# First full version: gated cross-attention in raw engine programs, with split float32r projections, a software pipeline over 16 batches and double-buffered scores

A Trainium2 kernel in raw Bass, reviewed for correctness before it was run.

## The reference

~~~python
import numpy as np
import jax
import jax.numpy as jnp
def _softmax(x, axis=-1):
    return jax.nn.softmax(x, axis=axis)
def _gelu(x):
    return jax.nn.gelu(x, approximate=True)
def _silu(x):
    return jax.nn.silu(x)
def _sigmoid(x):
    return jax.nn.sigmoid(x)
def _layernorm(x, axis=-1, eps=1e-05):
    m = jnp.mean(x, axis=axis, keepdims=True)
    v = jnp.var(x, axis=axis, keepdims=True)
    return (x - m) / jnp.sqrt(v + eps)
def _scatter_add(tgt, idx, src, axis=0):
    return tgt.at[idx].add(src)
def _segment_sum(src, seg, n):
    return jax.ops.segment_sum(src, seg, n)
kernel_name = 'mk_xattn_seq_d1_seqx_r4_7878ed'
def setup_inputs(seed: int=0):
    np.random.seed(seed)
    _w = jnp.asarray
    def _rec_inputs():
        import jax
        import jax.numpy as jnp
        _rk = jax.random.key(seed)
        x = -0.0003929 + 0.9999 * jax.random.normal(jax.random.fold_in(_rk, 1), (16, 100, 512), jnp.float32)
        _lenS = 100 - jax.random.randint(jax.random.fold_in(_rk, 7), (16,), 0, max(1, 100 // 4) + 1, jnp.int32)
        _lenS2 = 361 - jax.random.randint(jax.random.fold_in(_rk, 8), (16,), 0, max(1, 361 // 4) + 1, jnp.int32)
        _ctx_2048P = jax.random.normal(jax.random.fold_in(_rk, 11), (16, 16, 512), jnp.float32)
        _ctx_2048c = jax.random.dirichlet(jax.random.fold_in(_rk, 511), 0.3 * jnp.ones((16,), jnp.float32), (16, 361))
        _ctx_2048t = jnp.einsum('bsk,bkd->bsd', _ctx_2048c, _ctx_2048P)
        _ctx_2048t = _ctx_2048t * jax.lax.rsqrt(jnp.mean(jnp.square(_ctx_2048t)) + 1e-12) * 0.953939
        ctx_2048 = -8.57375e-05 + 0.999917 * (_ctx_2048t + 0.3 * jax.random.normal(jax.random.fold_in(_rk, 611), (16, 361, 512), jnp.float32))
        _validS = jnp.arange(100)[None, :] < _lenS[:, None]
        _validS2 = jnp.arange(361)[None, :] < _lenS2[:, None]
        _causal = jnp.tril(jnp.ones((100, 100), dtype=bool))
        mask_BxS2_bf1 = jnp.ones((16, 361), dtype=bool)
        return (x, ctx_2048, mask_BxS2_bf1)
    x, ctx_2048, mask_BxS2_bf1 = _rec_inputs()
    def _L0_xattn_setup():
        import jax, jax.numpy as jnp
        import numpy as np
        HIDDEN = 512
        HEADS = 16
        HEAD_DIM = HIDDEN // HEADS
        LN_EPS = 1e-05
        GATE_INIT = 0.5
        def _layer_norm(x, gamma, beta):
            mu = jnp.mean(x, axis=-1, keepdims=True)
            var = jnp.mean(jnp.square(x - mu), axis=-1, keepdims=True)
            return (x - mu) * jax.lax.rsqrt(var + LN_EPS) * gamma + beta
        key = jax.random.key(seed)
        ks = jax.random.split(key, 8)
        B, T_TEXT, T_AUDIO = (4, 512, 375)
        s = 0.02
        return {'hidden_states': jax.random.normal(ks[0], (B, T_TEXT, HIDDEN), jnp.float32), 'audio_kv': jax.random.normal(ks[1], (B, T_AUDIO, HIDDEN), jnp.float32), 'audio_attention_mask': jnp.ones((B, T_AUDIO), dtype=bool), 'Wq': jax.random.normal(ks[2], (HIDDEN, HIDDEN), jnp.float32) * s, 'Wk': jax.random.normal(ks[3], (HIDDEN, HIDDEN), jnp.float32) * s, 'Wv': jax.random.normal(ks[4], (HIDDEN, HIDDEN), jnp.float32) * s, 'Wo': jax.random.normal(ks[5], (HIDDEN, HIDDEN), jnp.float32) * s, 'ln_gamma': jnp.ones((HIDDEN,), jnp.float32), 'ln_beta': jnp.zeros((HIDDEN,), jnp.float32), 'gate': jnp.array([GATE_INIT], jnp.float32)}
    _L0_xattn_all = _L0_xattn_setup()
    _L0_xattn_in = {k: v for k, v in _L0_xattn_all.items() if k in ('Wq', 'Wk', 'Wv', 'Wo', 'ln_gamma', 'ln_beta', 'gate')}
    del _L0_xattn_all
    return {'x': x, 'ctx_2048': ctx_2048, 'mask_BxS2_bf1': mask_BxS2_bf1, 'L0_xattn_Wq': _L0_xattn_in['Wq'], 'L0_xattn_Wk': _L0_xattn_in['Wk'], 'L0_xattn_Wv': _L0_xattn_in['Wv'], 'L0_xattn_Wo': _L0_xattn_in['Wo'], 'L0_xattn_ln_gamma': _L0_xattn_in['ln_gamma'], 'L0_xattn_ln_beta': _L0_xattn_in['ln_beta'], 'L0_xattn_gate': _L0_xattn_in['gate']}
def reference(x, ctx_2048, mask_BxS2_bf1, L0_xattn_Wq, L0_xattn_Wk, L0_xattn_Wv, L0_xattn_Wo, L0_xattn_ln_gamma, L0_xattn_ln_beta, L0_xattn_gate):
    import jax
    import jax.numpy as jnp
    def _L0_xattn_ref(hidden_states, audio_kv, audio_attention_mask, Wq, Wk, Wv, Wo, ln_gamma, ln_beta, gate):
        import jax, jax.numpy as jnp
        import numpy as np
        HIDDEN = 512
        HEADS = 16
        HEAD_DIM = HIDDEN // HEADS
        LN_EPS = 1e-05
        GATE_INIT = 0.5
        def _layer_norm(x, gamma, beta):
            mu = jnp.mean(x, axis=-1, keepdims=True)
            var = jnp.mean(jnp.square(x - mu), axis=-1, keepdims=True)
            return (x - mu) * jax.lax.rsqrt(var + LN_EPS) * gamma + beta
        B, Tt, D = hidden_states.shape
        Ta = audio_kv.shape[1]
        scale = HEAD_DIM ** (-0.5)
        a = _layer_norm(audio_kv, ln_gamma, ln_beta)
        Q = (hidden_states @ Wq.T).reshape(B, Tt, HEADS, HEAD_DIM).transpose(0, 2, 1, 3)
        K = (a @ Wk.T).reshape(B, Ta, HEADS, HEAD_DIM).transpose(0, 2, 1, 3)
        V = (a @ Wv.T).reshape(B, Ta, HEADS, HEAD_DIM).transpose(0, 2, 1, 3)
        scores = jnp.einsum('bhtd,bhsd->bhts', Q, K) * scale
        mask = audio_attention_mask[:, None, None, :]
        scores = jnp.where(mask, scores, jnp.float32(-jnp.inf))
        attn = jax.nn.softmax(scores, axis=-1)
        out = jnp.einsum('bhts,bhsd->bhtd', attn, V)
        out = out.transpose(0, 2, 1, 3).reshape(B, Tt, D)
        out = out @ Wo.T
        return hidden_states + jnp.tanh(gate) * out
    x = _L0_xattn_ref(x, ctx_2048, mask_BxS2_bf1, L0_xattn_Wq, L0_xattn_Wk, L0_xattn_Wv, L0_xattn_Wo, L0_xattn_ln_gamma, L0_xattn_ln_beta, L0_xattn_gate)
    return x
_drawn_inputs = setup_inputs
def setup_inputs(seed=0):
    import zlib
    import numpy as np
    out = dict(_drawn_inputs(seed))
    spreads = {'L0_xattn_ln_gamma': (1.0, 0.6), 'L0_xattn_ln_beta': (0.0, 0.8)}
    factors = {'L0_xattn_Wq': 8.0, 'L0_xattn_Wk': 8.0}
    for name, (base, spread) in spreads.items():
        noise = np.random.default_rng([zlib.crc32(name.encode()), seed]).standard_normal(out[name].shape)
        drawn = base * np.exp(spread * noise) if base else spread * noise
        out[name] = jnp.asarray(drawn.astype(out[name].dtype))
    for name, factor in factors.items():
        out[name] = (out[name] * factor).astype(out[name].dtype)
    return out
~~~

## The kernel

A first version; none has passed the check yet.

The kernel computes layer norm of the context, Q/K/V projections, 16-head masked softmax attention, the output projection and the gated residual for 16 batches. The Q/K/V projections and scores use float32r operands split into high and low parts, with three products each, to keep near-fp32 accuracy at the faster matmul rate. Q is computed once for all batches. Each step then runs attention for batch b, prepares K and V for b+1, normalises b+2, and finishes the softmax division and output projection of b-1. Large buffers are shared: `probs` holds raw Wq and Wv, `io` holds raw Wk, `v_sb` holds xT, and `wqh`/`wql` become the odd block-diagonal Q.

~~~python
from contextlib import ExitStack
import concourse.bass as bass
from concourse import mybir
F32 = mybir.dt.float32
F32R = mybir.dt.float32r
I32 = mybir.dt.int32
ALU = mybir.AluOpType
ACT = mybir.ActivationFunctionType
P = 128
HEAD_DIM = 32
LN_EPS = 1e-5
RSQRT_MAGIC = float(0x5F3759DF)
NEWTON_STEPS = 3
LN_STEPS = 5 + 3 * NEWTON_STEPS
class Batch:
    def __init__(self, n, parity, pair):
        self.n, self.parity, self.pair = n, parity, pair
    def after(self, k):
        p = self.parity + k
        return Batch(self.n + k, p % 2, self.pair + p // 2)
def batch(n):
    return Batch(n, n % 2, n // 2)
def xattn_program(nc, x, xT, ctx, mask, wqT, wkT, wvT, woT, gamma, beta, gate, out):
    B, T, D = x.shape
    S = ctx.shape[1]
    H = D // HEAD_DIM
    DC = D // P
    HG = P // HEAD_DIM
    G = H // HG
    SC = (S + P - 1) // P
    S_LAST = S - (SC - 1) * P
    S_EVEN = S + S % 2
    GT = HG * T
    QB = 4
    QN = B // QB
    QCOLS = QB * T
    VW = HEAD_DIM + 2
    OV = HEAD_DIM + 1
    U_NT, U_K, U_OUT, U_V = 0, DC, 2 * DC, 2 * DC + 1
    UNITS = 2 * DC + SC
    assert D == 512 and G == DC and SC == 3 and QCOLS <= 400 and GT <= 512 and B % QB == 0
    rows = [P] * (SC - 1) + [S_LAST]
    scale = HEAD_DIM ** -0.5
    sums_dram = nc.dram_tensor("sums_scratch", [2, H, T], F32, kind="Internal").ap()
    recip_dram = nc.dram_tensor("recip_scratch", [2, H, T], F32, kind="Internal").ap()
    with ExitStack() as stack:
        def sb(name, shape, dt=F32):
            return stack.enter_context(nc.sbuf_tensor(name, shape, dt))
        def sem(name):
            return stack.enter_context(nc.semaphore(name))
        ctx_sb = sb("ctx_sb", [P, 2, SC, D])
        nTh = sb("nTh", [P, DC, QCOLS], F32R)
        nTl = sb("nTl", [P, DC, QCOLS], F32R)
        wqh = sb("wqh", [P, DC, D], F32R)
        wql = sb("wql", [P, DC, D], F32R)
        wkh = sb("wkh", [P, DC, D], F32R)
        wkl = sb("wkl", [P, DC, D], F32R)
        wvh = sb("wvh", [P, DC, D], F32R)
        wvl = sb("wvl", [P, DC, D], F32R)
        wo_sb = sb("wo_sb", [P, DC, D])
        q_sb = sb("q_sb", [P, G, B * T])
        kTh = sb("kTh", [P, 2, G, SC * P], F32R)
        kTl = sb("kTl", [P, 2, G, SC * P], F32R)
        v_sb = sb("v_sb", [P, 2, SC, H, VW])
        qblk_even = sb("qblk_even", [P, 2, G, HG, T], F32R)
        probs = sb("probs", [P, 2, SC, GT])
        colmax = sb("colmax", [P, 2, GT])
        rowmax = sb("rowmax", [P, 2, GT])
        attn_raw = sb("attn_raw", [P, 2, G * T])
        recip_bc = sb("recip_bc", [P, 2, G * T])
        attnT = sb("attnT", [P, G, T])
        sums = sb("sums", [H, T])
        recips = sb("recips", [H, T])
        io = sb("io", [P, 2, 2, D])
        x_rows, out_rows = io[:, 0], io[:, 1]
        ident = sb("ident", [P, P])
        mask_u8 = sb("mask_u8", [B, S], mybir.dt.uint8)
        mask_f = sb("mask_f", [B, SC * P])
        mask_bias = sb("mask_bias", [P, B, SC])
        gamma_sb = sb("gamma_sb", [P, DC])
        beta_sb = sb("beta_sb", [P, DC])
        beta_bc = sb("beta_bc", [P, P])
        k_bias = sb("k_bias", [P, G])
        v_bias = sb("v_bias", [P, D])
        gate_sb = sb("gate_sb", [P, 2])
        stats = sb("stats", [P, SC, 6])
        mean_var = sb("mean_var", [P, SC, 2])
        var_eps = sb("var_eps", [P, SC])
        half_bits = sb("half_bits", [P, SC], I32)
        rstd = sb("rstd", [P, SC])
        newton_a = sb("newton_a", [P, SC])
        newton_b = sb("newton_b", [P, SC])
        qblk_odd_h = wqh[:].rearrange("p a b -> p (a b)")[:, 0:G * GT].rearrange(
            "p (g j t) -> p g j t", g=G, j=HG)
        qblk_odd_l = wql[:].rearrange("p a b -> p (a b)")[:, 0:G * GT].rearrange(
            "p (g j t) -> p g j t", g=G, j=HG)
        qblk_h = [qblk_even[:, 0], qblk_odd_h]
        qblk_l = [qblk_even[:, 1], qblk_odd_l]
        wq_raw = probs[:].rearrange("p a c n -> p (a c n)")[:, 0:DC * D].rearrange("p (k n) -> p k n", k=DC)
        wv_raw = wq_raw
        wk_raw = io[:].rearrange("p a b n -> p (a b) n")
        v_flat = v_sb[:].rearrange("p a c h w -> p (a c h w)")
        xT_raw = [v_flat[:, i * DC * QCOLS:(i + 1) * DC * QCOLS].rearrange("p (k n) -> p k n", k=DC)
                  for i in range(2)]
        ps_s = stack.enter_context(nc.psum_tensor("ps_s", [P, SC, 512], F32))
        ps_av = stack.enter_context(nc.psum_tensor("ps_av", [P, 2, 512], F32))
        ps_w = stack.enter_context(nc.psum_tensor("ps_w", [P, 3, 512], F32))
        q_banks = [[ps_s[:, 0], ps_s[:, 1], ps_s[:, 2], ps_w[:, 0]],
                   [ps_w[:, 1], ps_w[:, 2], ps_av[:, 0], ps_av[:, 1]]]
        small_in = sem("small_in")
        wq_in, wk_in, wv_in, wo_in = sem("wq_in"), sem("wk_in"), sem("wv_in"), sem("wo_in")
        xT_in = [sem("xT_in0"), sem("xT_in1")]
        ctx_in = [sem("ctx_in0"), sem("ctx_in1")]
        x_in = [sem("x_in0"), sem("x_in1")]
        ident_ready = sem("ident_ready")
        setup = sem("setup")
        mask_cast = sem("mask_cast")
        maskT_in_psum, mask_bias_ready = sem("maskT_in_psum"), sem("mask_bias_ready")
        gate_ready = sem("gate_ready")
        wq_hi, wq_lo = sem("wq_hi"), sem("wq_lo")
        wk_hi, wk_lo = sem("wk_hi"), sem("wk_lo")
        wv_hi, wv_lo = sem("wv_hi"), sem("wv_lo")
        xT_hi, xT_lo = sem("xT_hi"), sem("xT_lo")
        xT_used = sem("xT_used")
        q_in_psum, q_kept = sem("q_in_psum"), sem("q_kept")
        kb_in_psum, kb_ready = sem("kb_in_psum"), sem("kb_ready")
        vb_in_psum, vb_ready = sem("vb_in_psum"), sem("vb_ready")
        beta_bc_ready, beta_bc_used = sem("beta_bc_ready"), sem("beta_bc_used")
        qblk_zeroed = sem("qblk_zeroed")
        pads_ready = sem("pads_ready")
        ln_step = sem("ln_step")
        normed = sem("normed")
        nT_in_psum, k_in_psum, v_in_psum = sem("nT_in_psum"), sem("k_in_psum"), sem("v_in_psum")
        out_in_psum = sem("out_in_psum")
        nT_hi, k_hi = sem("nT_hi"), sem("k_hi")
        drained = sem("drained")
        qblk_hi, qblk_ready = sem("qblk_hi"), sem("qblk_ready")
        s_in_psum, s_kept = sem("s_in_psum"), sem("s_kept")
        max_partial, colmax_ready, rowmax_ready = sem("max_partial"), sem("colmax_ready"), sem("rowmax_ready")
        shifted, probs_ready, av_done = sem("shifted"), sem("probs_ready"), sem("av_done")
        attn_kept = sem("attn_kept")
        sums_out, sums_in = sem("sums_out"), sem("sums_in")
        recips_ready, recips_out, recips_in = sem("recips_ready"), sem("recips_out"), sem("recips_in")
        attnT_ready = sem("attnT_ready")
        out_ready = sem("out_ready")
        stored = [sem("stored0"), sem("stored1")]
        block = stack.enter_context(nc.Block())
        def steps(engine, step):
            step(batch(0), True, True, False)
            with engine.Fori(0, (B - 4) // 2) as i:
                for k in range(2):
                    step(Batch(2 * i + 1 + k, (1 + k) % 2, i + (1 + k) // 2), True, True, True)
            for n in range(B - 3, B):
                step(batch(n), n + 1 < B, n + 2 < B, True)
        @block.sync
        def _(sp):
            def load_ctx(b, again):
                if again:
                    sp.wait_ge(nT_in_psum, DC * (b.n - 1))
                sp.dma_start(ctx_sb[:, b.parity, 0:SC - 1],
                             ctx[b.n, 0:(SC - 1) * P].rearrange("(c p) d -> p c d", p=P)
                             ).then_inc(ctx_in[b.parity], 16)
                sp.dma_start(ctx_sb[0:S_LAST, b.parity, SC - 1],
                             ctx[b.n, (SC - 1) * P:S]).then_inc(ctx_in[b.parity], 16)
            def load_xT(i, again):
                if again:
                    sp.wait_ge(xT_lo, DC * (i - 1))
                sp.dma_start(xT_raw[i % 2], xT[:, i * QCOLS:(i + 1) * QCOLS].rearrange(
                    "(k p) n -> p k n", p=P)).then_inc(xT_in[i % 2], 16)
            def weights(w):
                return w.rearrange("(k p) n -> p k n", p=P)
            for k in range(DC):
                sp.dma_start(wq_raw[:, k], wqT[k * P:(k + 1) * P]).then_inc(wq_in, 16)
            load_xT(0, False)
            load_ctx(batch(0), False)
            load_xT(1, False)
            sp.dma_start(gamma_sb[:], gamma).then_inc(small_in, 16)
            sp.dma_start(beta_sb[:], beta).then_inc(small_in, 16)
            sp.dma_start(gate_sb[:, 0:1], gate[None, :].to_broadcast([P, 1])).then_inc(small_in, 16)
            sp.dma_start(mask_u8[:], mask).then_inc(small_in, 16)
            sp.dma_start(wk_raw, weights(wkT)).then_inc(wk_in, 16)
            load_ctx(batch(1), False)
            sp.wait_ge(wq_lo, DC)
            sp.dma_start(wv_raw, weights(wvT)).then_inc(wv_in, 16)
            sp.dma_start(wo_sb[:], weights(woT)).then_inc(wo_in, 16)
            for i in range(2, QN):
                load_xT(i, True)
            load_ctx(batch(2), True)
            def load_x(b, again):
                if again:
                    sp.wait_ge(out_ready, b.n - 1)
                sp.dma_start(x_rows[0:T, b.parity], x[b.n]).then_inc(x_in[b.parity], 16)
            sp.wait_ge(wk_lo, DC)
            sp.wait_ge(kb_in_psum, 1)
            load_x(batch(0), False)
            load_x(batch(1), False)
            def sums_round_trip(b):
                sp.wait_ge(attn_kept, 2 * b.n + 2)
                flat = sums_dram[b.parity].rearrange("(a s g) t -> a s (g t)", a=2, s=2)
                for half in range(2):
                    row = 64 * half + HEAD_DIM
                    sp.dma_start(flat[half:half + 1], attn_raw[row:row + 1]).then_inc(sums_out, 16)
                sp.wait_ge(sums_out, 32 * b.n + 32)
                sp.dma_start(sums[:], sums_dram[b.parity]).then_inc(sums_in, 16)
                sp.wait_ge(recips_ready, b.n + 1)
                sp.dma_start(recip_dram[b.parity], recips[:]).then_inc(recips_out, 16)
                sp.wait_ge(recips_out, 16 * b.n + 16)
                back = recip_dram[b.parity].rearrange("(a s g) t -> a (s g t)", a=2, s=2)
                for half in range(2):
                    lo = 64 * half
                    sp.dma_start(recip_bc[lo:lo + HEAD_DIM].rearrange("p a n -> p (a n)"),
                                 back[half:half + 1].to_broadcast([HEAD_DIM, 2 * G * T])
                                 ).then_inc(recips_in, 16)
            def store(b):
                sp.wait_ge(out_ready, b.n + 1)
                sp.dma_start(out[b.n], out_rows[0:T, b.parity]).then_inc(stored[b.parity], 16)
            def step(b, more, more2, prev):
                if prev:
                    sums_round_trip(b.after(-1))
                if more2 and not (isinstance(b.n, int) and b.n + 3 >= B):
                    load_ctx(b.after(3), True)
                if prev:
                    store(b.after(-1))
                    if more:
                        load_x(b.after(1), True)
            steps(sp, step)
            last = batch(B - 1)
            sums_round_trip(last)
            store(last)
            for parity in range(2):
                sp.wait_ge(stored[parity], 16 * (B // 2))
        @block.tensor
        def _(pe):
            def split_product(dst, wh, wl, mh, ml, start, stop):
                nc.tensor.matmul(dst, wh, mh, start=start, stop=False)
                nc.tensor.matmul(dst, wh, ml, start=False, stop=False)
                return nc.tensor.matmul(dst, wl, mh, start=False, stop=stop)
            for i in range(QN):
                for k in range(DC):
                    if i == 0:
                        pe.wait_ge(wq_lo, k + 1)
                    pe.wait_ge(xT_lo, DC * i + k + 1)
                    for g in range(G):
                        if k == 0 and i >= 2:
                            pe.wait_ge(q_kept, G * (i - 2) + g + 1)
                        last = split_product(q_banks[i % 2][g][:, 0:QCOLS],
                                             wqh[:, k, g * P:(g + 1) * P], wql[:, k, g * P:(g + 1) * P],
                                             nTh[:, k], nTl[:, k], k == 0, k == DC - 1)
                        if k == DC - 1 and g < G - 1:
                            last.then_inc(q_in_psum, 1)
                    last.then_inc(xT_used, 1)
            pe.wait_ge(q_kept, G * QN)
            pe.wait_ge(ident_ready, 2)
            pe.wait_ge(mask_cast, 1)
            for c in range(SC):
                last = nc.tensor.transpose(ps_s[:, 0, c * B:(c + 1) * B], mask_f[:, c * P:(c + 1) * P],
                                           ident[0:B, 0:B])
            last.then_inc(maskT_in_psum, 1)
            pe.wait_ge(wk_in, 16)
            pe.wait_ge(small_in, 64)
            for g in range(G):
                for k in range(DC):
                    last = nc.tensor.matmul(ps_s[:, 1, g:g + 1], wk_raw[:, k, g * P:(g + 1) * P],
                                            beta_sb[:, k:k + 1], start=k == 0, stop=k == DC - 1)
            last.then_inc(kb_in_psum, 1)
            pe.wait_ge(wv_in, 16)
            for k in range(DC):
                pe.wait_ge(beta_bc_ready, k + 1)
                nc.tensor.matmul(ps_s[:, 2, :], beta_bc[:], wv_raw[:, k], start=k == 0,
                                 stop=k == DC - 1).then_inc(vb_in_psum, 1)
            def bank_free(b, u):
                if not (isinstance(b.n, int) and UNITS * b.n + u - 2 <= 0):
                    pe.wait_ge(drained, UNITS * b.n + u - 2)
            def transposes(b):
                pe.wait_ge(normed, b.n + 1)
                for k in range(DC):
                    u = U_NT + k
                    bank_free(b, u)
                    for c in range(SC):
                        last = nc.tensor.transpose(ps_w[:, u % 3, c * P:c * P + rows[c]],
                                                   ctx_sb[0:rows[c], b.parity, c, k * P:(k + 1) * P],
                                                   ident[0:rows[c], 0:rows[c]])
                    last.then_inc(nT_in_psum, 1)
            def k_projection(b, g):
                u = U_K + g
                pe.wait_ge(drained, UNITS * b.n + max(DC, u - 2))
                for k in range(DC):
                    last = split_product(ps_w[:, u % 3, 0:S_EVEN],
                                         wkh[:, k, g * P:(g + 1) * P], wkl[:, k, g * P:(g + 1) * P],
                                         nTh[:, k, 0:S_EVEN], nTl[:, k, 0:S_EVEN], k == 0, k == DC - 1)
                last.then_inc(k_in_psum, 1)
            def v_projection(b, c):
                u = U_V + c
                if c < SC - 1:
                    pe.wait_ge(drained, UNITS * b.n + U_K + 3 + c)
                elif not (isinstance(b.n, int) and b.n < 2):
                    pe.wait_ge(out_ready, b.n - 1)
                for k in range(DC):
                    at = slice(c * P, c * P + rows[c])
                    last = split_product(ps_w[0:rows[c], u % 3, :], nTh[:, k, at], nTl[:, k, at],
                                         wvh[:, k], wvl[:, k], k == 0, k == DC - 1)
                last.then_inc(v_in_psum, 1)
            def scores(b, g):
                if g == 0:
                    pe.wait_ge(drained, UNITS * b.n + U_K + G)
                    pe.wait_ge(qblk_ready, b.n + 1)
                for c in range(SC):
                    if not (isinstance(b.n, int) and b.n == 0 and g == 0):
                        pe.wait_ge(s_kept, SC * (G * b.n + g - 1) + c + 1)
                    at = slice(c * P, (c + 1) * P)
                    split_product(ps_s[:, c, 0:GT], kTh[:, b.parity, g, at], kTl[:, b.parity, g, at],
                                  qblk_h[b.parity][:, g], qblk_l[b.parity][:, g], True, True
                                  ).then_inc(s_in_psum, 1)
            def weighted_values(b, g):
                pe.wait_ge(probs_ready, G * b.n + g + 1)
                if g == 0:
                    pe.wait_ge(drained, UNITS * b.n + UNITS)
                    if not (isinstance(b.n, int) and b.n == 0):
                        pe.wait_ge(attn_kept, 2 * b.n)
                for slot in range(2):
                    for c in range(SC):
                        for half in range(2):
                            j = 2 * slot + half
                            last = nc.tensor.matmul(
                                ps_av[64 * half:64 * half + OV, slot, g * T:(g + 1) * T],
                                v_sb[0:rows[c], b.parity, c, HG * g + j, 0:OV],
                                probs[0:rows[c], g % 2, c, j * T:(j + 1) * T],
                                start=c == 0, stop=c == SC - 1)
                last.then_inc(av_done, 1)
            def out_projection(b):
                pe.wait_ge(attnT_ready, b.n + 1)
                for g in range(G):
                    last = nc.tensor.matmul(ps_w[0:T, U_OUT % 3, :], attnT[:, g], wo_sb[:, g],
                                            start=g == 0, stop=g == G - 1)
                last.then_inc(out_in_psum, 1)
            pe.wait_ge(vb_ready, 1)
            pe.wait_ge(kb_ready, 1)
            pe.wait_ge(mask_bias_ready, 1)
            pe.wait_ge(wk_lo, DC)
            transposes(batch(0))
            for g in range(G):
                k_projection(batch(0), g)
            pe.wait_ge(wv_lo, DC)
            for c in range(SC):
                v_projection(batch(0), c)
            def step(b, more, more2, prev):
                n = b.after(1)
                scores(b, 0)
                if more:
                    transposes(n)
                    k_projection(n, 0)
                scores(b, 1)
                if more:
                    k_projection(n, 1)
                    k_projection(n, 2)
                weighted_values(b, 0)
                scores(b, 2)
                if more:
                    k_projection(n, 3)
                weighted_values(b, 1)
                scores(b, 3)
                if prev:
                    pe.wait_ge(drained, UNITS * n.n + (U_K + 2 if more else 0))
                    out_projection(b.after(-1))
                weighted_values(b, 2)
                if more:
                    v_projection(n, 0)
                    v_projection(n, 1)
                weighted_values(b, 3)
                if more:
                    v_projection(n, 2)
            pe.wait_ge(wo_in, 16)
            steps(pe, step)
            pe.wait_ge(out_ready, B - 1)
            out_projection(batch(B - 1))
        @block.scalar
        def _(act):
            act.wait_ge(small_in, 64)
            nc.scalar.activation(gate_sb[:, 1:2], gate_sb[:, 0:1], ACT.Tanh).then_inc(gate_ready, 1)
            for k in range(DC):
                act.wait_ge(wq_in, 16 * DC)
                nc.scalar.copy(wqh[:, k], wq_raw[:, k]).then_inc(wq_hi, 1)
            def split_xT(i):
                for k in range(DC):
                    if k == 0:
                        act.wait_ge(xT_in[i % 2], 16 * (i // 2 + 1))
                    if i >= 1:
                        act.wait_ge(xT_used, DC * (i - 1) + k + 1)
                    nc.scalar.copy(nTh[:, k], xT_raw[i % 2][:, k]).then_inc(xT_hi, 1)
            def keep_q(i):
                for g in range(G):
                    if g < G - 1:
                        act.wait_ge(q_in_psum, (G - 1) * i + g + 1)
                    else:
                        act.wait_ge(xT_used, DC * (i + 1))
                    nc.scalar.copy(q_sb[:, g, i * QCOLS:(i + 1) * QCOLS],
                                   q_banks[i % 2][g][:, 0:QCOLS]).then_inc(q_kept, 1)
            split_xT(0)
            split_xT(1)
            act.wait_ge(wk_in, 16)
            for k in range(DC):
                nc.scalar.activation(wkh[:, k], wk_raw[:, k], ACT.Identity,
                                     scale=gamma_sb[:, k:k + 1]).then_inc(wk_hi, 1)
            keep_q(0)
            split_xT(2)
            act.wait_ge(wv_in, 16)
            for k in range(DC):
                nc.scalar.activation(wvh[:, k], wv_raw[:, k], ACT.Identity,
                                     scale=gamma_sb[:, k:k + 1]).then_inc(wv_hi, 1)
            keep_q(1)
            split_xT(3)
            keep_q(2)
            keep_q(3)
            def keep_nT_hi(b):
                for k in range(DC):
                    act.wait_ge(nT_in_psum, DC * b.n + k + 1)
                    nc.scalar.copy(nTh[:, k, 0:S], ps_w[:, (U_NT + k) % 3, 0:S]).then_inc(nT_hi, 1)
            def keep_k_hi(b, g):
                act.wait_ge(k_in_psum, G * b.n + g + 1)
                nc.scalar.activation(kTh[:, b.parity, g, 0:S], ps_w[:, (U_K + g) % 3, 0:S],
                                     ACT.Identity, bias=k_bias[:, g:g + 1]).then_inc(k_hi, 1)
            def block_q_hi(b):
                for j in range(HG):
                    at = slice(HEAD_DIM * j, HEAD_DIM * (j + 1))
                    nc.scalar.copy(qblk_h[b.parity][at, :, j], q_sb[at, :, bass.ds(b.n * T, T)]
                                   ).then_inc(qblk_hi, 1)
            def keep_scores(b, g):
                if not (isinstance(b.n, int) and b.n == 0 and g < 2):
                    act.wait_ge(av_done, G * b.n + g - 1)
                for c in range(SC):
                    act.wait_ge(s_in_psum, SC * (G * b.n + g) + c + 1)
                    act.wait_ge(mask_bias_ready, 1)
                    nc.scalar.activation(probs[:, g % 2, c], ps_s[:, c, 0:GT], ACT.Identity,
                                         bias=mask_bias[:, bass.ds(b.n, 1), c]).then_inc(s_kept, 1)
            def exponentials(b, g):
                act.wait_ge(shifted, G * b.n + g + 1)
                nc.scalar.activation(probs[:, g % 2], probs[:, g % 2], ACT.Exp,
                                     scale=scale).then_inc(probs_ready, 1)
            def keep_attn(b):
                act.wait_ge(av_done, G * b.n + G)
                if not (isinstance(b.n, int) and b.n == 0):
                    act.wait_ge(attnT_ready, b.n)
                for half in range(2):
                    at = slice(64 * half, 64 * half + OV)
                    nc.scalar.copy(attn_raw[at], ps_av[at, :, 0:G * T]).then_inc(attn_kept, 1)
            act.wait_ge(kb_ready, 1)
            act.wait_ge(mask_bias_ready, 1)
            act.wait_ge(pads_ready, 1)
            act.wait_ge(qblk_zeroed, 2)
            keep_nT_hi(batch(0))
            block_q_hi(batch(0))
            for g in range(G):
                keep_k_hi(batch(0), g)
            def step(b, more, more2, prev):
                n = b.after(1)
                keep_scores(b, 0)
                if more:
                    keep_nT_hi(n)
                    keep_k_hi(n, 0)
                keep_scores(b, 1)
                if more:
                    keep_k_hi(n, 1)
                exponentials(b, 0)
                if more:
                    keep_k_hi(n, 2)
                    block_q_hi(n)
                keep_scores(b, 2)
                exponentials(b, 1)
                if more:
                    keep_k_hi(n, 3)
                keep_scores(b, 3)
                exponentials(b, 2)
                exponentials(b, 3)
                keep_attn(b)
            steps(act, step)
        @block.gpsimd
        def _(pool):
            nc.gpsimd.memset(ident[:], 0.0).then_inc(ident_ready, 1)
            pool.wait_ge(ident_ready, 1)
            nc.gpsimd.affine_select(out=ident[:], in_=ident[:], compare_op=ALU.not_equal, fill=1.0,
                                    base=0, pattern=[[-1, P]], channel_multiplier=1
                                    ).then_inc(ident_ready, 1)
            nc.gpsimd.memset(qblk_even[:].bitcast(F32), 0.0).then_inc(qblk_zeroed, 1)
            pool.wait_ge(xT_used, DC * QN)
            nc.gpsimd.memset(wqh[:].bitcast(F32), 0.0)
            nc.gpsimd.memset(wql[:].bitcast(F32), 0.0).then_inc(qblk_zeroed, 1)
            def block_q_lo(b):
                for j in range(HG):
                    at = slice(HEAD_DIM * j, HEAD_DIM * (j + 1))
                    pool.wait_ge(qblk_hi, HG * b.n + j + 1)
                    last = nc.gpsimd.tensor_tensor(qblk_l[b.parity][at, :, j],
                                                   q_sb[at, :, bass.ds(b.n * T, T)],
                                                   qblk_h[b.parity][at, :, j], ALU.subtract)
                last.then_inc(qblk_ready, 1)
            def row_maximum(b, g):
                if not (isinstance(b.n, int) and b.n == 0 and g < 2):
                    pool.wait_ge(shifted, G * b.n + g - 1)
                pool.wait_ge(colmax_ready, G * b.n + g + 1)
                pool.wait_ge(ident_ready, 2)
                nc.gpsimd.partition_all_reduce(rowmax[:, g % 2], colmax[:, g % 2], P,
                                               bass.bass_isa.ReduceOp.max).then_inc(rowmax_ready, 1)
            pool.wait_ge(qblk_zeroed, 2)
            block_q_lo(batch(0))
            def step(b, more, more2, prev):
                row_maximum(b, 0)
                row_maximum(b, 1)
                if more:
                    block_q_lo(b.after(1))
                row_maximum(b, 2)
                row_maximum(b, 3)
            steps(pool, step)
        @block.vector
        def _(dve):
            def layer_norm_stats(b):
                dve.wait_ge(ctx_in[b.parity], 32 * (b.pair + 1))
                for c in range(SC):
                    last = nc.vector.bn_stats(stats[0:rows[c], c], ctx_sb[0:rows[c], b.parity, c])
                last.then_inc(ln_step, 1)
            def layer_norm_rstd(b):
                base = LN_STEPS * b.n
                dve.wait_ge(ln_step, base + 1)
                dve.wait_ge(setup, 1)
                for c in range(SC):
                    last = nc.vector.bn_aggr(mean_var[0:rows[c], c], stats[0:rows[c], c])
                last.then_inc(ln_step, 1)
                dve.wait_ge(ln_step, base + 2)
                nc.vector.tensor_scalar(var_eps[:], mean_var[:, :, 1], LN_EPS, None,
                                        ALU.add).then_inc(ln_step, 1)
                dve.wait_ge(ln_step, base + 3)
                nc.vector.tensor_scalar(half_bits[:], var_eps[:].bitcast(I32), 1, None,
                                        ALU.logical_shift_right).then_inc(ln_step, 1)
                dve.wait_ge(ln_step, base + 4)
                nc.vector.tensor_scalar(rstd[:].bitcast(I32), half_bits[:], -1.0, RSQRT_MAGIC,
                                        ALU.mult, ALU.add).then_inc(ln_step, 1)
                for k in range(NEWTON_STEPS):
                    dve.wait_ge(ln_step, base + 5 + 3 * k)
                    nc.vector.scalar_tensor_tensor(newton_a[:], rstd[:], -0.5, rstd[:], ALU.mult,
                                                   ALU.mult).then_inc(ln_step, 1)
                    dve.wait_ge(ln_step, base + 6 + 3 * k)
                    nc.vector.tensor_tensor(newton_b[:], newton_a[:], var_eps[:],
                                            ALU.mult).then_inc(ln_step, 1)
                    dve.wait_ge(ln_step, base + 7 + 3 * k)
                    nc.vector.scalar_tensor_tensor(rstd[:], newton_b[:], 1.5, rstd[:], ALU.add,
                                                   ALU.mult).then_inc(ln_step, 1)
            def layer_norm_apply(b):
                dve.wait_ge(ln_step, LN_STEPS * b.n + LN_STEPS)
                for c in range(SC):
                    at = ctx_sb[0:rows[c], b.parity, c]
                    last = nc.vector.tensor_scalar(at, at, mean_var[0:rows[c], c, 0:1],
                                                   rstd[0:rows[c], c:c + 1], ALU.subtract, ALU.mult)
                last.then_inc(normed, 1)
            def layer_norm(b):
                layer_norm_stats(b)
                layer_norm_rstd(b)
                layer_norm_apply(b)
            nc.vector.memset(mean_var[:], 1.0).then_inc(setup, 1)
            nc.vector.memset(mask_f[:], 0.0).then_inc(setup, 1)
            nc.vector.memset(kTh[:, :, :, S:SC * P].bitcast(F32), 0.0)
            nc.vector.memset(kTl[:, :, :, S:SC * P].bitcast(F32), 0.0).then_inc(pads_ready, 1)
            for k in range(DC):
                dve.wait_ge(wq_hi, k + 1)
                nc.vector.tensor_tensor(wql[:, k], wq_raw[:, k], wqh[:, k], ALU.subtract).then_inc(wq_lo, 1)
            def split_xT(i):
                for k in range(DC):
                    dve.wait_ge(xT_hi, DC * i + k + 1)
                    nc.vector.tensor_tensor(nTl[:, k], xT_raw[i % 2][:, k], nTh[:, k],
                                            ALU.subtract).then_inc(xT_lo, 1)
            split_xT(0)
            dve.wait_ge(small_in, 64)
            dve.wait_ge(setup, 2)
            nc.vector.tensor_copy(mask_f[:, 0:S], mask_u8[:]).then_inc(mask_cast, 1)
            layer_norm(batch(0))
            split_xT(1)
            for k in range(DC):
                dve.wait_ge(wk_hi, k + 1)
                nc.vector.scalar_tensor_tensor(wkl[:, k], wk_raw[:, k], gamma_sb[:, k:k + 1],
                                               wkh[:, k], ALU.mult, ALU.subtract).then_inc(wk_lo, 1)
            split_xT(2)
            for k in range(DC):
                dve.wait_ge(wv_hi, k + 1)
                nc.vector.scalar_tensor_tensor(wvl[:, k], wv_raw[:, k], gamma_sb[:, k:k + 1],
                                               wvh[:, k], ALU.mult, ALU.subtract).then_inc(wv_lo, 1)
            layer_norm(batch(1))
            split_xT(3)
            dve.wait_ge(maskT_in_psum, 1)
            nc.vector.tensor_scalar(mask_bias[:], ps_s[:, 0, 0:SC * B].rearrange("p (c b) -> p b c", c=SC),
                                    1.0, 3e38, ALU.subtract, ALU.mult).then_inc(setup, 1)
            dve.wait_ge(setup, 3)
            nc.vector.tensor_scalar(mask_bias[:], mask_bias[:], 10.0, None, ALU.mult
                                    ).then_inc(mask_bias_ready, 1)
            dve.wait_ge(kb_in_psum, 1)
            nc.vector.tensor_copy(k_bias[:], ps_s[:, 1, 0:G]).then_inc(kb_ready, 1)
            for k in range(DC):
                dve.wait_ge(ident_ready, 2)
                if k:
                    dve.wait_ge(vb_in_psum, k)
                nc.vector.tensor_scalar(beta_bc[:], ident[:], 0.0, beta_sb[:, k:k + 1], ALU.mult,
                                        ALU.add).then_inc(beta_bc_ready, 1)
            dve.wait_ge(vb_in_psum, DC)
            nc.vector.tensor_copy(v_bias[:], ps_s[:, 2, :]).then_inc(vb_ready, 1)
            nc.vector.memset(v_sb[:, :, :, :, HEAD_DIM:HEAD_DIM + 1], 1.0).then_inc(setup, 1)
            def keep_nT_lo(b):
                for k in range(DC):
                    dve.wait_ge(nT_hi, DC * b.n + k + 1)
                    nc.vector.tensor_tensor(nTl[:, k, 0:S], ps_w[:, (U_NT + k) % 3, 0:S],
                                            nTh[:, k, 0:S], ALU.subtract).then_inc(drained, 1)
            def keep_k_lo(b, g):
                dve.wait_ge(k_hi, G * b.n + g + 1)
                nc.vector.scalar_tensor_tensor(kTl[:, b.parity, g, 0:S], ps_w[:, (U_K + g) % 3, 0:S],
                                               k_bias[:, g:g + 1], kTh[:, b.parity, g, 0:S],
                                               ALU.add, ALU.subtract).then_inc(drained, 1)
            def keep_v(b, c):
                dve.wait_ge(v_in_psum, SC * b.n + c + 1)
                nc.vector.tensor_tensor(
                    v_sb[0:rows[c], b.parity, c, :, 0:HEAD_DIM],
                    ps_w[0:rows[c], (U_V + c) % 3, :].rearrange("p (h d) -> p h d", h=H),
                    v_bias[0:rows[c]].rearrange("p (h d) -> p h d", h=H), ALU.add).then_inc(drained, 1)
            def column_maximum(b, g):
                dve.wait_ge(s_kept, SC * (G * b.n + g) + 2)
                nc.vector.tensor_tensor(colmax[:, g % 2], probs[:, g % 2, 0], probs[:, g % 2, 1],
                                        ALU.max).then_inc(max_partial, 1)
                dve.wait_ge(s_kept, SC * (G * b.n + g) + 3)
                dve.wait_ge(max_partial, G * b.n + g + 1)
                nc.vector.tensor_tensor(colmax[:, g % 2], colmax[:, g % 2], probs[:, g % 2, 2],
                                        ALU.max).then_inc(colmax_ready, 1)
            def shift(b, g):
                dve.wait_ge(rowmax_ready, G * b.n + g + 1)
                nc.vector.tensor_tensor(probs[:, g % 2], probs[:, g % 2],
                                        rowmax[:, g % 2:g % 2 + 1].to_broadcast([P, SC, GT]),
                                        ALU.subtract).then_inc(shifted, 1)
            def invert_sums(b):
                dve.wait_ge(sums_in, 16 * b.n + 16)
                nc.vector.reciprocal(recips[:], sums[:]).then_inc(recips_ready, 1)
            def scale_attn(b):
                dve.wait_ge(recips_in, 32 * b.n + 32)
                if not (isinstance(b.n, int) and b.n == 0):
                    dve.wait_ge(out_in_psum, b.n)
                for slot in range(2):
                    for half in range(2):
                        j = 2 * slot + half
                        at = slice(64 * half, 64 * half + HEAD_DIM)
                        last = nc.vector.tensor_tensor(
                            attnT[HEAD_DIM * j:HEAD_DIM * (j + 1)].rearrange("p g t -> p (g t)"),
                            attn_raw[at, slot], recip_bc[at, slot], ALU.mult)
                last.then_inc(attnT_ready, 1)
            def gated_residual(b):
                dve.wait_ge(out_in_psum, b.n + 1)
                dve.wait_ge(x_in[b.parity], 16 * (b.pair + 1))
                if not (isinstance(b.n, int) and b.n < 2):
                    dve.wait_ge(stored[b.parity], 16 * b.pair)
                nc.vector.scalar_tensor_tensor(out_rows[0:T, b.parity], ps_w[0:T, U_OUT % 3, :],
                                               gate_sb[0:T, 1:2], x_rows[0:T, b.parity],
                                               ALU.mult, ALU.add).then_inc(out_ready, 1)
            dve.wait_ge(gate_ready, 1)
            keep_nT_lo(batch(0))
            for g in range(G):
                keep_k_lo(batch(0), g)
            dve.wait_ge(setup, 4)
            for c in range(SC):
                keep_v(batch(0), c)
            def step(b, more, more2, prev):
                n = b.after(1)
                column_maximum(b, 0)
                if more:
                    keep_nT_lo(n)
                if prev:
                    invert_sums(b.after(-1))
                if more:
                    keep_k_lo(n, 0)
                column_maximum(b, 1)
                shift(b, 0)
                if more:
                    keep_k_lo(n, 1)
                    keep_k_lo(n, 2)
                shift(b, 1)
                column_maximum(b, 2)
                if more:
                    keep_k_lo(n, 3)
                if prev:
                    scale_attn(b.after(-1))
                column_maximum(b, 3)
                if more2:
                    layer_norm_stats(b.after(2))
                shift(b, 2)
                if more2:
                    layer_norm_rstd(b.after(2))
                if prev:
                    gated_residual(b.after(-1))
                shift(b, 3)
                if more2:
                    layer_norm_apply(b.after(2))
                if more:
                    for c in range(SC):
                        keep_v(n, c)
            steps(dve, step)
            invert_sums(batch(B - 1))
            scale_attn(batch(B - 1))
            gated_residual(batch(B - 1))
_INS = ["x", "xT", "ctx", "mask", "wqT", "wkT", "wvT", "woT", "gamma", "beta", "gate"]
def kernel(**inputs):
    import numpy as np
    import concourse.bacc as bacc
    from concourse.bass_utils import run_bass_kernel_spmd
    x = np.asarray(inputs["x"])
    B, T, D = x.shape
    laid = {
        "x": x,
        "xT": x.transpose(2, 0, 1).reshape(D, B * T),
        "ctx": np.asarray(inputs["ctx_2048"]),
        "mask": np.asarray(inputs["mask_BxS2_bf1"]).view(np.uint8),
        "wqT": np.asarray(inputs["L0_xattn_Wq"]).T,
        "wkT": np.asarray(inputs["L0_xattn_Wk"]).T,
        "wvT": np.asarray(inputs["L0_xattn_Wv"]).T,
        "woT": np.asarray(inputs["L0_xattn_Wo"]).T,
        "gamma": np.asarray(inputs["L0_xattn_ln_gamma"]).reshape(D // P, P).T,
        "beta": np.asarray(inputs["L0_xattn_ln_beta"]).reshape(D // P, P).T,
        "gate": np.asarray(inputs["L0_xattn_gate"]),
    }
    nc = bacc.Bacc("TRN2", target_bir_lowering=False, num_devices=1)
    arrays, args = {}, []
    for name in _INS:
        a = np.ascontiguousarray(laid[name])
        arrays["in_" + name] = a
        args.append(nc.dram_tensor("in_" + name, a.shape, mybir.dt.from_np(a.dtype),
                                   kind="ExternalInput").ap())
    args.append(nc.dram_tensor("out_rows_dram", (B, T, D), F32, kind="ExternalOutput").ap())
    xattn_program(nc, *args)
    r = run_bass_kernel_spmd(nc, [arrays], core_ids=[0])
    return r.results[0]["out_rows_dram"]
~~~

## The check

The check is the build for the chip, then a run in the instruction-level simulator with its race detector on. The run must end, and the outputs must be finite and agree with the reference within bounds. The ways it can end:

A. it passes
B. a data race: two accesses to the same memory (SBUF, PSUM or DRAM) that nothing orders, a PSUM bank conflict among them
C. a semaphore race: a wait that different increments can meet, or an increment or clear that is not ordered with a wait and can change what the wait sees
D. deadlock or hang: instructions wait on each other for ever, whether the build finds the cycle, the simulator stops, or the run times out
E. NaN or inf turns up in an output or on the way
F. wrong values: finite, but they differ from the reference by more than the check allows
G. a read of memory that was never written or still holds another tile's data, or an access out of bounds
H. the build refuses the kernel: no space, an operand or instruction that the hardware rules do not allow, or a check of the builder such as low-precision accumulation
I. the chip stops the program with an error

## The review, before the run

Sizes: S=361, rows 128/128/105, GT=400, UNITS=11. SBUF comes to about 192.3 KiB per partition, under the roughly 208 KiB usable. PSUM uses 3+2+3 = 8 banks.

**`ps_w` rotation.** Units 0–3 are transposes, 4–7 K, 8 output, 9–11 V, on bank u%3. `drained` rises 4+4+3 = 11 per batch.
- Transposes wait 11n+u-2. Unit 0 needs V chunk 0 of n-1, which is 11(n-1)+9 = 11n-2. Unit 3 needs unit 0, which is 11n+1. Both match.
- K waits `max(DC, u - 2)`. This covers all of nT, and covers K0 for u=7 (5).
- V0 and V1 wait 7 and 8, which are K2 and K3 on the same banks.
- V2 shares bank 2 with the output of n-2 and waits `out_ready` ≥ n-1.
- The output projection waits 11n+6 (K1), or 176 in the last step, the exact total.

ACT reads each bank first and DVE follows on `nT_hi`/`k_hi`, so those reads never collide.

**`ps_s`, `ps_av`.** Scores wait per chunk on `s_kept`. Weighted values wait `attn_kept` ≥ 2n. The two open groups in one `ps_av` bank lie on partitions 0–32 and 64–96. These are different quadrants, so by the Trainium skill's PSUM page one start flag does not clear the other's bits.

**Shared storage.**
- Wv loads after `wq_lo`=4. The first write of `probs` follows scores, which follow `vb_ready` and `wv_lo`.
- x loads over Wk after `wk_lo` and `kb_in_psum`.
- xT loads 2 and 3 wait `xT_lo` 4 and 8.
- `wqh`/`wql` are cleared after `xT_used`=16, and ACT waits `qblk_zeroed` 2.

**Softmax buffers.** `keep_scores` waits `av_done` 4b+g-1, the reader of g-2. `rowmax` waits `shifted` likewise. `colmax` is rewritten only after the shift of g-2, which waited on the reduction.

**Sum round trip.** SP waits 32n+32 on `sums_out`, then `recips_ready`, then `recips_out`. DVE inverts batch n only after scaling n-1, so `recips` and `recip_bc` are free in time; SP reloads `sums` only after its `recips_ready` wait for n-1. The (half, slot, g) order is the same out and back.

**Same-engine dependences.** Each layer-norm step has a wait; 5+3·3 = 14 matches `LN_STEPS`. `max_partial` covers `colmax`. `k_bias` and `v_bias` come back to DVE ordered through ACT and PE. `q_sb` is ordered through `q_kept` and `kb_ready`.

**Deadlock.** The loop covers n=1..12, with 0 and 13–15 peeled. Contexts 0–2 load early, 3 in step 0, and 4–15 in steps 1–12. Following one step across engines shows every wait met by earlier work: K1 and K2 are issued before weighted values 0, K3 before weighted values 1, and output b-1 before V2. No cycle found.

**Uninitialised reads.** K reads column 361 of `nTh`/`nTl`, left there by the 400-column xT split. Pad keys are zeroed. `mean_var` is preset to 1. V and probability matmuls use only 105 rows of the last chunk.

**Layout and numerics.** Gamma is folded into Wk and Wv, and beta is added through biases from the raw weights. Head 4g+j lands on partitions 32j of chunk g, matching `wo_sb[:, g]`. The bit trick for rstd loses low bits in fp32 arithmetic, but three Newton steps recover them. Dropping low×low costs about 2^-24.

**Least trusted.** `mask_bias` is multiplied by 3e38 and then by 10, so pad keys become -inf. Valid keys stay 0·10 = 0. Chunk 0 keeps the maximum finite, -inf minus a finite value stays -inf, and exp gives 0; the pad rows are not read by the value matmul. Outputs stay finite, but a simulator that rejects any infinite intermediate would stop here.

Next are operand rules: the register-indexed bias `mask_bias[:, bass.ds(b.n, 1), c]`, float32r storage cleared through an F32 view, and a 105-column float32r stationary operand. Moving counts are even (362, 400, 512). No line closes these questions, but nothing supplied forbids them.

Chances: A 50, B 6, C 2, D 3, E 13, F 6, G 3, H 16, I 1.

Forecast: A

## The result

The version produced NaN or inf.

~~~text
NonfiniteError: mask_bias has 23 nonfinite elements, 17.96875%
~~~

## The repair

A later version passed the same check. Against the failing version:

~~~diff
--- before.py
+++ after.py
@@ -9,6 +9,7 @@
 P = 128
 HEAD_DIM = 32
 LN_EPS = 1e-5
+MASKED = -1e30
 RSQRT_MAGIC = float(0x5F3759DF)
 NEWTON_STEPS = 3
 LN_STEPS = 5 + 3 * NEWTON_STEPS
@@ -76,7 +77,11 @@
         ident = sb("ident", [P, P])
         mask_u8 = sb("mask_u8", [B, S], mybir.dt.uint8)
         mask_f = sb("mask_f", [B, SC * P])
-        mask_bias = sb("mask_bias", [P, B, SC])
+        mask_bias = sb("mask_bias", [P, B * SC])
+        maskT = sb("maskT", [P, SC * B])
+        ones = sb("ones", [P, P])
+        key_count = sb("key_count", [P, B])
+        mask_now = sb("mask_now", [P, 2, SC])
         gamma_sb = sb("gamma_sb", [P, DC])
         beta_sb = sb("beta_sb", [P, DC])
         beta_bc = sb("beta_bc", [P, P])
@@ -116,6 +121,7 @@
         setup = sem("setup")
         mask_cast = sem("mask_cast")
         maskT_in_psum, mask_bias_ready = sem("maskT_in_psum"), sem("mask_bias_ready")
+        maskT_kept, count_in_psum = sem("maskT_kept"), sem("count_in_psum")
         gate_ready = sem("gate_ready")
         wq_hi, wq_lo = sem("wq_hi"), sem("wq_lo")
         wk_hi, wk_lo = sem("wk_hi"), sem("wk_lo")
@@ -128,6 +134,8 @@
         beta_bc_ready, beta_bc_used = sem("beta_bc_ready"), sem("beta_bc_used")
         qblk_zeroed = sem("qblk_zeroed")
         pads_ready = sem("pads_ready")
+        mask_copied = sem("mask_copied")
+        waited_dve, waited_pool = sem("waited_dve"), sem("waited_pool")
         ln_step = sem("ln_step")
         normed = sem("normed")
         nT_in_psum, k_in_psum, v_in_psum = sem("nT_in_psum"), sem("k_in_psum"), sem("v_in_psum")
@@ -256,6 +264,9 @@
                 last = nc.tensor.transpose(ps_s[:, 0, c * B:(c + 1) * B], mask_f[:, c * P:(c + 1) * P],
                                            ident[0:B, 0:B])
             last.then_inc(maskT_in_psum, 1)
+            pe.wait_ge(maskT_kept, 1)
+            nc.tensor.matmul(ps_s[:, 0, SC * B:2 * SC * B], ones[:], maskT[:], start=True,
+                             stop=True).then_inc(count_in_psum, 1)
             pe.wait_ge(wk_in, 16)
             pe.wait_ge(small_in, 64)
             for g in range(G):
@@ -424,14 +435,17 @@
                     at = slice(HEAD_DIM * j, HEAD_DIM * (j + 1))
                     nc.scalar.copy(qblk_h[b.parity][at, :, j], q_sb[at, :, bass.ds(b.n * T, T)]
                                    ).then_inc(qblk_hi, 1)
+                nc.scalar.copy(mask_now[:, b.parity], mask_bias[:, bass.ds(b.n * SC, SC)]
+                               ).then_inc(mask_copied, 1)
             def keep_scores(b, g):
                 if not (isinstance(b.n, int) and b.n == 0 and g < 2):
                     act.wait_ge(av_done, G * b.n + g - 1)
+                if g == 0:
+                    act.wait_ge(mask_copied, b.n + 1)
                 for c in range(SC):
                     act.wait_ge(s_in_psum, SC * (G * b.n + g) + c + 1)
-                    act.wait_ge(mask_bias_ready, 1)
                     nc.scalar.activation(probs[:, g % 2, c], ps_s[:, c, 0:GT], ACT.Identity,
-                                         bias=mask_bias[:, bass.ds(b.n, 1), c]).then_inc(s_kept, 1)
+                                         bias=mask_now[:, b.parity, c:c + 1]).then_inc(s_kept, 1)
             def exponentials(b, g):
                 act.wait_ge(shifted, G * b.n + g + 1)
                 nc.scalar.activation(probs[:, g % 2], probs[:, g % 2], ACT.Exp,
@@ -492,13 +506,15 @@
                                                    q_sb[at, :, bass.ds(b.n * T, T)],
                                                    qblk_h[b.parity][at, :, j], ALU.subtract)
                 last.then_inc(qblk_ready, 1)
+                pool.wait_ge(qblk_ready, b.n + 1)
             def row_maximum(b, g):
                 if not (isinstance(b.n, int) and b.n == 0 and g < 2):
                     pool.wait_ge(shifted, G * b.n + g - 1)
                 pool.wait_ge(colmax_ready, G * b.n + g + 1)
-                pool.wait_ge(ident_ready, 2)
+                pool.sem_inc(waited_pool, 1)
                 nc.gpsimd.partition_all_reduce(rowmax[:, g % 2], colmax[:, g % 2], P,
                                                bass.bass_isa.ReduceOp.max).then_inc(rowmax_ready, 1)
+                pool.wait_ge(rowmax_ready, G * b.n + g + 1)
             pool.wait_ge(qblk_zeroed, 2)
             block_q_lo(batch(0))
             def step(b, more, more2, prev):
@@ -519,7 +535,7 @@
             def layer_norm_rstd(b):
                 base = LN_STEPS * b.n
                 dve.wait_ge(ln_step, base + 1)
-                dve.wait_ge(setup, 1)
+                dve.sem_inc(waited_dve, 1)
                 for c in range(SC):
                     last = nc.vector.bn_aggr(mean_var[0:rows[c], c], stats[0:rows[c], c])
                 last.then_inc(ln_step, 1)
@@ -553,6 +569,7 @@
                 layer_norm_stats(b)
                 layer_norm_rstd(b)
                 layer_norm_apply(b)
+            nc.vector.memset(ones[:], 1.0)
             nc.vector.memset(mean_var[:], 1.0).then_inc(setup, 1)
             nc.vector.memset(mask_f[:], 0.0).then_inc(setup, 1)
             nc.vector.memset(kTh[:, :, :, S:SC * P].bitcast(F32), 0.0)
@@ -583,11 +600,20 @@
             layer_norm(batch(1))
             split_xT(3)
             dve.wait_ge(maskT_in_psum, 1)
-            nc.vector.tensor_scalar(mask_bias[:], ps_s[:, 0, 0:SC * B].rearrange("p (c b) -> p b c", c=SC),
-                                    1.0, 3e38, ALU.subtract, ALU.mult).then_inc(setup, 1)
-            dve.wait_ge(setup, 3)
-            nc.vector.tensor_scalar(mask_bias[:], mask_bias[:], 10.0, None, ALU.mult
-                                    ).then_inc(mask_bias_ready, 1)
+            by_batch = maskT[:].rearrange("p (c b) -> p b c", c=SC)
+            biases = mask_bias[:].rearrange("p (b c) -> p b c", c=SC)
+            nc.vector.tensor_copy(maskT[:], ps_s[:, 0, 0:SC * B]).then_inc(maskT_kept, 1)
+            dve.wait_ge(maskT_kept, 1)
+            nc.vector.tensor_scalar(biases, by_batch, 1.0, -MASKED, ALU.subtract, ALU.mult
+                                    ).then_inc(setup, 1)
+            dve.wait_ge(count_in_psum, 1)
+            nc.vector.tensor_reduce(key_count[:], ps_s[:, 0, SC * B:2 * SC * B].rearrange(
+                "p (c b) -> p b c", c=SC), mybir.AxisListType.X, ALU.add).then_inc(setup, 1)
+            dve.wait_ge(setup, 4)
+            nc.vector.reciprocal(key_count[:], key_count[:]).then_inc(setup, 1)
+            dve.wait_ge(setup, 5)
+            nc.vector.scalar_tensor_tensor(biases, key_count[:].unsqueeze(2).to_broadcast([P, B, SC]),
+                                           0.0, biases, ALU.mult, ALU.add).then_inc(mask_bias_ready, 1)
             dve.wait_ge(kb_in_psum, 1)
             nc.vector.tensor_copy(k_bias[:], ps_s[:, 1, 0:G]).then_inc(kb_ready, 1)
             for k in range(DC):
@@ -655,7 +681,7 @@
             keep_nT_lo(batch(0))
             for g in range(G):
                 keep_k_lo(batch(0), g)
-            dve.wait_ge(setup, 4)
+            dve.wait_ge(setup, 6)
             for c in range(SC):
                 keep_v(batch(0), c)
             def step(b, more, more2, prev):
~~~

## Which parts matter

Each of these was run through the same check:

- only the part of the repair at lines 12 to 79 (from `RSQRT_MAGIC = float(0x5F3759DF)`) of the failing version: was refused by the build ("IndexError: too many indices for AP: access pattern is 2-dimensional, but 3 were indexed /   line 480, in _: steps(act, step) /   line 154, in steps: step(batch(0), True, True, False)")
- only the part of the repair at lines 119 to 131 (from `gate_ready = sem("gate_ready")`) of the failing version: produced NaN or inf, as before
- the repair without its part at lines 259 to 427 (from `pe.wait_ge(wk_in, 16)`) of the failing version: deadlocked ("DeadlockException: Deadlock detected! / simulate(): machine quiescent with 30 timeline(s) still parked — deadlock: /   core 0 I-2053: parked on SemWait { wait: SyncWait { sync_type: semaphore, id: 131, ant_name: Some("kb_ready"), wait_mode: sem_ge_imm, wait_value: Some(1), wait_reg: None }, receive_overhead_ns: 4 }")
- the repair without its part at lines 430 to 495 (from `for c in range(SC):`) of the failing version: was refused by the build ("IndexError: too many indices for AP: access pattern is 2-dimensional, but 3 were indexed /   line 488, in _: steps(act, step) /   line 157, in steps: step(batch(0), True, True, False)")
- the repair without its part at lines 499 to 522 (from `pool.wait_ge(ident_ready, 2)`) of the failing version: failed with a data race ("RaceCondition: Serialization hazard (Pool instruction with Q7 core 2 reading SBUF partitions 32-47 then Pool instruction with Q7 core 0 reading SBUF partitions 32-47): the earlier instruction is Pool instruction #17 and engine Pool is only synchronized with Pool instructions through #16 when the current instruction issues; two Q7 cores both reading, or both writing, the same 16 SBUF partitions at the same time can corrupt data and hang the Pool engine (seen on trn2 hardware). Make the Pool engine wait for the earlier instruction's completion before it is")
- the repair without its part at lines 556 to 658 (from `nc.vector.memset(mean_var[:], 1.0).then_inc(setup, 1)`) of the failing version: deadlocked ("DeadlockException: Deadlock detected! / simulate(): machine quiescent with 15 timeline(s) still parked — deadlock: /   core 0 I-2055: parked on SemWait { wait: SyncWait { sync_type: semaphore, id: 131, ant_name: Some("kb_ready"), wait_mode: sem_ge_imm, wait_value: Some(1), wait_reg: None }, receive_overhead_ns: 4 }")

## Why

**The fault.** These lines build an infinity on purpose, in two steps:

`1.0, 3e38, ALU.subtract, ALU.mult).then_inc(setup, 1)`
`nc.vector.tensor_scalar(mask_bias[:], mask_bias[:], 10.0, None, ALU.mult`

`mask_f` is cleared to 0 and only columns 0 to 360 receive the mask, which is all ones in this check. The three chunks span 384 key slots, so 384 - 361 = 23 slots keep 0. All 23 lie in chunk 2, on partitions 105 to 127.

A real key gives (1 - 1) · 3e38 · 10 = 0. A pad slot gives (0 - 1) · 3e38 = -3e38, which fp32 still holds. Times 10 it is -3e39, beyond the fp32 limit of about 3.4e38, so it becomes -inf.

**The message.** 23 elements at 17.96875% means a view of 128 elements. The whole tensor has 128 · 16 · 3 = 6144 elements, and its 16 · 23 = 368 infinities would be 5.99%. The numbers therefore fit the one-column operand `bias=mask_bias[:, bass.ds(b.n, 1), c]` with c = 2, not the DVE write. In code order its first read is in `keep_scores(b, 0)` of `step(batch(0), ...)`. The message names neither the batch nor the instruction.

**What removes it.** `MASKED = -1e30`, used as `1.0, -MASKED, ALU.subtract, ALU.mult`, with the multiplication by 10 gone. Pad slots now hold -1e30. A score plus that, less a finite maximum, still has exponential 0. The weight is unchanged and no infinity exists, so this cures the fault.

`ones`, the count matmul, `key_count` and its reciprocal supply what a finite constant loses. A batch with no valid key gets 0 · (1/0), meant as NaN like the reference. Here each count is 361, so the term adds 0. That branch was not run.

**The runs of parts.**
- The semaphore declarations alone (lines 119 to 131) fail as before.
- The part at lines 12 to 79 alone is refused. It makes `mask_bias` two-dimensional while the activation still uses three indices. The repair without lines 430 to 495 fails for the same reason.
- Without lines 259 to 427 nothing raises `count_in_psum`. DVE stops there, before the copy that raises `kb_ready`.
- Without lines 556 to 658 nothing raises `maskT_kept`. PE waits on it before the matmuls that raise `kb_in_psum`; DVE waits on that and never raises `kb_ready`. This run also restores the overflow, but deadlocks first.

These refusals and deadlocks show only that the parts depend on each other.

**A second fault behind the first.** Without lines 499 to 522 the run ends in a race between Pool instructions whose Q7 cores touch the same partitions. That part adds `pool.wait_ge(rowmax_ready, G * b.n + g + 1)` after each reduction. The failing version lacks this wait too, and lacks `pool.wait_ge(qblk_ready, b.n + 1)`, so a cure of the mask alone would very probably stop at such a race (not run). It has nothing to do with the infinity.

**Not settled.** The smallest change, 1e30 for 3e38 without the second multiplication and with the old shape, was not run. No run shows whether `mask_now`, the `sem_inc` lines or the DVE change inside lines 499 to 522 are needed for their own sake.

## On a chip

For this mask, probably only the checker objects: the Trainium skill's page "ScalarE: Activation LUTs" reports exp of -inf measured as 0, and by the code the value matmul never reads the 23 pad rows. What the `Identity` activation returns for -inf on a chip is shown by nothing here. The separate Pool race is another matter: its tool message says such overlap can corrupt data and hang the Pool engine, seen on trn2 hardware.

## The review in hindsight

The review named the cause: "`mask_bias` is multiplied by 3e38 and then by 10, so pad keys become -inf." It even added that "a simulator that rejects any infinite intermediate would stop here". It then chose A, with 13 for E.

The step that went wrong was resting A on "Outputs stay finite". That sentence, which nothing here contradicts, answered whether the infinity reaches `out`, while letter E also covers an infinity "on the way". The infinity was certain from two constants and the 23 unfilled slots, in every batch. What remained open about it was whether the check stops at such an operand; the wording of E pointed to yes, and the review still gave A 50.

It also missed the Pool fault. "Same-engine dependences" goes through DVE and, with `q_sb`, data that ACT writes; it names no pair of Pool instructions. `row_maximum(b, 1)` and `block_q_lo(b.after(1))` stand back to back in the Pool step, and the second reduction's `rowmax_ready` is not waited for by Pool. The waits in `block_q_lo` are on `qblk_hi`; that reduction does not raise it, and the values waited for do not depend on it.

The operand doubts, the register-indexed bias among them, did not stop the build, and the message fits a read of that bias. At batch 0 its index is the constant 0, however, so no run here shows the register-indexed form being read.

## What to carry to other kernels

Multiply every mask constant out to the end for the pad slots as well as the real keys, and compare it with the fp32 limit; an infinity that later becomes a harmless zero can still stop a run when an instruction reads it. A large finite bias such as -1e30 gives the same zero weights, but a fully masked row then needs its own handling. Go through consecutive Pool instructions as through two engines: the Trainium skill's "GPSIMD Engine Reference" says the Q7 cores are not held together between instructions, so where a cross-partition reduction stands before or after other Pool work on the same partitions, check that the later instruction is ordered behind the earlier one's completion, for example by a wait on its semaphore or through another engine that waited on it. A first failure can hide a second.
